# A change to a kernel

A Trainium2 kernel in Tile for eight cores. Each change is traced through the code before it is run; then its result is given, and at the end why.

## The inputs

From the reference program:

~~~python
kernel_name = 'mk_decoder_postln_d1_seqx_r4_24ba00'
~~~

The reference program's inputs, by name, type and shape, before any split over the cores:

~~~text
x: bfloat16 [8, 256, 256]
ctx_1024: bfloat16 [8, 256, 256]
L0_attn_W_kv: bfloat16 [256, 64]
L0_attn_g_kv: bfloat16 [64]
L0_attn_W_kdec: bfloat16 [64, 256]
L0_attn_W_vdec: bfloat16 [64, 256]
L0_attn_W_q: bfloat16 [256, 128]
L0_attn_W_qdec: bfloat16 [128, 256]
L0_attn_W_krope: bfloat16 [256, 512]
L0_attn_W_qrope: bfloat16 [128, 512]
L0_attn_W_o: bfloat16 [256, 256]
L0_xattn_W: bfloat16 [256, 256]
L0_xattn_b: bfloat16 [256]
L0_ffn_Wg: bfloat16 [256, 8]
L0_ffn_bg: bfloat16 [8]
L0_ffn_W1: bfloat16 [8, 256, 1024]
L0_ffn_b1: bfloat16 [8, 1024]
L0_ffn_W2: bfloat16 [8, 1024, 256]
L0_ffn_b2: bfloat16 [8, 256]
~~~

## The kernel

This version passes the check below.

~~~python
import numpy as np
import ml_dtypes
import concourse.bass as bass
import concourse.tile as tile
from concourse import mybir
BF = mybir.dt.bfloat16
F32 = mybir.dt.float32
F16 = mybir.dt.float16
I32 = mybir.dt.int32
U32 = mybir.dt.uint32
AF = mybir.ActivationFunctionType
OP = mybir.AluOpType
AX = mybir.AxisListType
ET = mybir.EngineType
CORES = ("core_a", "core_b", "hbm")
def input_shard_spec():
    return {"x": (CORES, None, None), "ctx_1024": (CORES, None, None)}
def _tables():
    inv = 1.0 / 10000.0 ** (np.arange(0, 32, 2, dtype=np.float32) / 32)
    fr = np.outer(np.arange(256, dtype=np.float32), inv)
    cos = np.cos(np.concatenate([fr, fr], -1)).T
    sin = np.sin(np.concatenate([fr, fr], -1)).T.copy()
    sin[:16] *= -1
    cos, sin = np.tile(cos, (4, 1)), np.tile(sin, (4, 1))
    rope = np.concatenate([np.concatenate([cos[:, u], cos[:, u], sin[:, u], sin[:, u]], 1)
                           for u in (slice(0, 128), slice(128, 256))], 1)
    lower = np.triu(np.ones((128, 128), np.float32), 1)
    par = (np.arange(128) // 16) % 2
    msk = np.stack([1 - par, par], 1).astype(np.float32)
    misc = np.concatenate([lower, np.ones((128, 128), np.float32), msk], 1)
    return [m.astype(ml_dtypes.bfloat16) for m in (np.eye(128, dtype=np.float32), rope, misc)]
def kernel(tc, ins, outs):
    nc = tc.nc
    PE, ACT, DVE, POOL, SP = nc.tensor, nc.scalar, nc.vector, nc.gpsimd, nc.sync
    ctx_ = []
    def open_(g):
        p = g.__enter__()
        ctx_.append(g)
        return p
    sb = open_(tc.sbuf_pool(name="sb", bufs=1))
    wk = open_(tc.sbuf_pool(name="wk", bufs=3))
    pb = open_(tc.psum_pool(name="pb", bufs=2))
    po = open_(tc.psum_pool(name="po", bufs=4))
    def big(dt=F32):
        return pb.tile([128, 2, 512] if dt == F32 else [128, 2, 1024], dt, tag="big", name="big")
    def small(dt=F32):
        return po.tile([128, 512] if dt == F32 else [128, 1024], dt, tag="small", name="small")
    c_id, c_rope, c_misc = [nc.inline_tensor(m, name="ctab%d" % i) for i, m in enumerate(_tables())]
    def load(eng, name, shape, src):
        t = sb.tile(shape, BF, name=name)
        eng.dma_start(out=t[:], in_=src)
        return t
    def kp(w):
        return ins[w].rearrange("(k p) n -> p k n", p=128)
    ACT.preload_act_table_set("natural_log_exp_and_others")
    x_sb = load(SP, "x_sb", [128, 2, 256], ins["x"][0].rearrange("(t p) d -> p t d", p=128))
    identt = load(ACT, "identt", [128, 128], c_id[:, :])
    wkv = load(SP, "wkv", [128, 2, 64], kp("L0_attn_W_kv"))
    wq = load(ACT, "wq", [128, 2, 128], kp("L0_attn_W_q"))
    wkr = load(SP, "wkr", [128, 2, 512], kp("L0_attn_W_krope"))
    wqr = load(ACT, "wqr", [128, 1, 512], kp("L0_attn_W_qrope"))
    misc = load(POOL, "misc", [128, 258], c_misc[:, :])
    gkv = load(POOL, "gkv", [64, 1], ins["L0_attn_g_kv"].rearrange("(p o) -> p o", o=1))
    rope = load(SP, "rope", [128, 2, 512], c_rope.rearrange("p (t n) -> p t n", t=2))
    wqd = load(POOL, "wqd", [128, 256], ins["L0_attn_W_qdec"][:, :])
    wkd = load(POOL, "wkd", [64, 256], ins["L0_attn_W_kdec"][:, :])
    wvd = load(SP, "wvd", [64, 256], ins["L0_attn_W_vdec"][:, :])
    c_sb = load(SP, "c_sb", [128, 2, 256], ins["ctx_1024"][0].rearrange("(t p) d -> p t d", p=128))
    wo = load(SP, "wo", [128, 2, 256], kp("L0_attn_W_o"))
    xw = load(SP, "xw", [128, 2, 256], kp("L0_xattn_W"))
    ident = identt[:]
    lower = misc[:, 0:128]
    ones = misc[:, 128:256]
    pmask = misc[:, 256:258]
    def padw(w, p, name):
        r = sb.tile([p, 16, 32], BF, name=name)
        POOL.memset(r[:], 0.0)
        POOL.tensor_copy(r[:, :, 0:16], w[:].rearrange("p (h i) -> p h i", i=16))
        return r
    epsk = sb.tile([128, 1], F32, name="epsk")
    POOL.memset(epsk[:], 1e-6)
    epsl = sb.tile([128, 1], F32, name="epsl")
    POOL.memset(epsl[:], 1e-5)
    wqdP = padw(wqd, 128, "wqdP")
    wkdP = padw(wkd, 64, "wkdP")
    vaug = sb.tile([128, 2, 16, 17], BF, name="vaug")
    POOL.memset(vaug[:, :, :, 16:17], 1.0)
    xb = load(POOL, "xb", [128, 256], ins["L0_xattn_b"][:].partition_broadcast(128))
    wg = load(POOL, "wg", [128, 2, 8], kp("L0_ffn_Wg"))
    bg = load(POOL, "bg", [128, 8], ins["L0_ffn_bg"][:].partition_broadcast(128))
    b2 = load(POOL, "b2", [8, 256], ins["L0_ffn_b2"][:, :])
    b1 = sb.tile([128, 128], BF, name="b1")
    POOL.memset(b1[:], 0.0)
    POOL.dma_start(out=b1[0:64, :], in_=ins["L0_ffn_b1"].rearrange("e (j f) -> (e j) f", f=128))
    caug = sb.tile([128, 2, 16, 17], BF, name="caug")
    POOL.memset(caug[:, :, :, 16:17], 1.0)
    POOL.tensor_copy(caug[:, :, :, 0:16], c_sb[:].rearrange("p t (h i) -> p t h i", i=16))
    iota5 = sb.tile([128, 512], F16, name="iota5")
    POOL.iota(iota5[:], [[1, 512]], base=0, channel_multiplier=0, allow_small_or_imprecise_dtypes=True)
    iota8 = sb.tile([128, 8], F32, name="iota8")
    POOL.iota(iota8[:], [[1, 8]], base=0, channel_multiplier=0, allow_small_or_imprecise_dtypes=True)
    w1 = sb.tile([128, 8, 2, 1024], BF, name="w1")
    w2 = sb.tile([128, 8, 8, 256], BF, name="w2")
    for e in range(8):
        SP.dma_start(out=w1[:, e], in_=ins["L0_ffn_W1"][e].rearrange("(k p) f -> p k f", p=128))
        SP.dma_start(out=w2[:, e], in_=ins["L0_ffn_W2"][e].rearrange("(j p) d -> p j d", p=128))
    def rot(w, k, name):
        r = sb.tile([128, k, 512], BF, name=name)
        wv = w[:].rearrange("p k (h s i) -> p (k h) s i", s=2, i=16)
        rv = r[:].rearrange("p k (h s i) -> p (k h) s i", s=2, i=16)
        DVE.tensor_copy(rv[:, :, 0, :], wv[:, :, 1, :])
        DVE.tensor_copy(rv[:, :, 1, :], wv[:, :, 0, :])
        return r
    def transposed(dst_of, src, evac, dt_cols=2):
        ps = small(BF)
        for k in range(2):
            PE.transpose(ps[:, k * 128:k * 128 + 128], src[:, k * 128:k * 128 + 128], ident)
        evac(dst_of, ps[:, 0:256].rearrange("p (k n) -> p k n", k=2))
    def vcopy(d, s):
        DVE.tensor_copy(d, s)
    def acopy(d, s):
        ACT.copy(d, s)
    xT = sb.tile([128, 2, 256], BF, name="xT")
    transposed(xT[:, :, 0:128], x_sb[:, 0], vcopy)
    transposed(xT[:, :, 128:256], x_sb[:, 1], acopy)
    pk = small()
    for k in range(2):
        PE.matmul(pk[0:64, 0:256], wkv[:, k], xT[:, k], start=(k == 0), stop=(k == 1))
    sq = sb.tile([64, 256], BF, name="sq")
    ACT.activation(sq[:], pk[0:64, 0:256], AF.Square)
    pq = small()
    for k in range(2):
        PE.matmul(pq[:, 0:256], wq[:, k], xT[:, k], start=(k == 0), stop=(k == 1))
    qcT = sb.tile([128, 256], BF, name="qcT")
    DVE.tensor_copy(qcT[:], pq[:, 0:256])
    wqrR = rot(wqr, 1, "wqrR")
    wkrR = rot(wkr, 2, "wkrR")
    pm = small()
    PE.matmul(pm[0:64, 0:256], ones[0:64, 0:64], sq[:], start=True, stop=True)
    lnr = sb.tile([64, 256], F32, name="lnr")
    ACT.activation(lnr[:], pm[0:64, 0:256], AF.Ln, bias=epsk[0:64], scale=1.0 / 64)
    rinv = sb.tile([64, 256], F32, name="rinv")
    ACT.activation(rinv[:], lnr[:], AF.Exp, scale=-0.5)
    kvT = sb.tile([64, 256], BF, name="kvT")
    DVE.scalar_tensor_tensor(kvT[:], pk[0:64, 0:256], gkv[:, 0:1], rinv[:], OP.mult, OP.mult)
    SC1 = float(1.0 / np.sqrt(48.0))
    qkR = [sb.tile([128, 4, 2, 128], BF, name="qkR%d" % t) for t in range(2)]
    qkC = [sb.tile([128, 4, 2, 128], BF, name="qkC%d" % t) for t in range(2)]
    def proj(t):
        ts = slice(t * 128, t * 128 + 128)
        for gp in range(2):
            ps = big()
            for gi in range(2):
                g = 2 * gp + gi
                gs = slice(g * 128, g * 128 + 128)
                for i, w in enumerate((wqr, wqrR)):
                    PE.matmul(ps[:, gi, i * 256:i * 256 + 128], w[:, 0, gs], qcT[:, ts], start=True, stop=True)
                for i, w in enumerate((wkr, wkrR)):
                    for k in range(2):
                        PE.matmul(ps[:, gi, i * 256 + 128:i * 256 + 256], w[:, k, gs], xT[:, k, ts], start=(k == 0), stop=(k == 1))
            tmp = wk.tile([128, 2, 512], BF, name="ropetmp")
            if gp == 1:
                raw = wk.tile([128, 2, 512], BF, name="roperaw")
                ACT.copy(raw[:], ps[:])
            else:
                raw = ps
            DVE.tensor_tensor(tmp[:], raw[:], rope[:, t].unsqueeze(1).to_broadcast([128, 2, 512]), OP.mult)
            DVE.tensor_tensor(qkR[t][:, 2 * gp:2 * gp + 2].rearrange("p g a n -> p g (a n)"),
                              tmp[:, :, 0:256], tmp[:, :, 256:512], OP.add)
        pc = big()
        for g in range(4):
            o = pc[:, g // 2, (g % 2) * 256:(g % 2) * 256 + 256]
            PE.matmul(o[:, 0:128], wqdP[:, 4 * g:4 * g + 4, :].rearrange("p h i -> p (h i)"), qcT[:, ts], start=True, stop=True)
            PE.matmul(o[:, 128:256], wkdP[:, 4 * g:4 * g + 4, :].rearrange("p h i -> p (h i)"), kvT[:, ts], start=True, stop=True)
        ACT.copy(qkC[t][:].rearrange("p (a b) c n -> p a (b c n)", a=2), pc[:])
        pv = small()
        PE.matmul(pv[:, 0:256], kvT[:, ts], wvd[:], start=True, stop=True)
        ACT.copy(vaug[:, t, :, 0:16], pv[:, 0:256].rearrange("p (h i) -> p h i", i=16))
    def self_scores(t, rp, gps):
        ps = big()
        nb = t + 1
        for gi, g in enumerate(gps):
            for kb in range(nb):
                c0 = (gi * nb + kb) * 128
                for src, first in ((qkC, True), (qkR, False)):
                    for ri in range(2):
                        r = 32 * (2 * rp + ri)
                        PE.matmul(ps[:, ri, c0:c0 + 128], src[kb][r:r + 32, g, 1, :], src[t][r:r + 32, g, 0, :],
                                  start=first, stop=not first)
        P = wk.tile([128, 2, 512], BF, name="P", bufs=4)
        ACT.activation(P[:], ps[:], AF.Exp, scale=SC1)
        pd = P[:].rearrange("p r (g b n) -> p (r g) b n", b=nb, n=128)[:, :, t, :]
        POOL.affine_select(pd, pd, [[0, 2 * len(gps)], [1, 128]], OP.is_ge, 0.0, base=0, channel_multiplier=-1)
        return P
    def self_av(t, o, rp, gps, P):
        nb = t + 1
        for gi, g in enumerate(gps):
            for ri in range(2):
                h = 4 * g + 2 * rp + ri
                for kb in range(nb):
                    c0 = (gi * nb + kb) * 128
                    PE.matmul(o[:, h * 17:h * 17 + 17], P[:, ri, c0:c0 + 128], vaug[:, kb, h, :], start=(kb == 0), stop=(kb == nb - 1))
    rec = sb.tile([128, 4, 16], F32, name="rec")
    def attn_out(t, which, o):
        ov = o[:, 0:272].rearrange("p (h i) -> p h i", i=17)
        rc = rec[:, 2 * which + t, :]
        DVE.reciprocal(rc.unsqueeze(2), ov[:, :, 16:17])
        att = wk.tile([128, 256], BF, name="att")
        DVE.tensor_tensor(att[:].rearrange("p (h i) -> p h i", i=16), ov[:, :, 0:16],
                          rc.unsqueeze(2).to_broadcast([128, 16, 16]), OP.mult)
        attT = wk.tile([128, 2, 128], BF, name="attT")
        transposed(attT[:], att[:], vcopy)
        return attT
    def layernorm(z, out):
        st = wk.tile([128, 6], F32, name="st")
        DVE.bn_stats(st[:], z)
        mv = wk.tile([128, 2], F32, name="mv")
        DVE.bn_aggr(mv[:], st[:])
        rs = wk.tile([128, 1], F32, name="rs")
        ACT.activation(rs[:], mv[:, 1:2], AF.Ln, bias=epsl[:], scale=1.0)
        rs2 = wk.tile([128, 1], F32, name="rs2")
        ACT.activation(rs2[:], rs[:], AF.Exp, scale=-0.5)
        DVE.tensor_scalar(out, z, mv[:, 0:1], rs2[:], OP.subtract, OP.mult)
    x1b = sb.tile([128, 2, 256], BF, name="x1b")
    x1T = sb.tile([128, 2, 256], BF, name="x1T")
    x2b = sb.tile([128, 2, 256], BF, name="x2b")
    x2T = sb.tile([128, 2, 256], BF, name="x2T")
    def post(t, which, o):
        attT = attn_out(t, which, o)
        w, res, dst, dstT = ((wo, x_sb, x1b, x1T), (xwT, x1b, x2b, x2T))[which]
        pz = small()
        PE.matmul(pz[:, 0:256], ident, res[:, t], start=True, stop=False)
        if which:
            PE.matmul(pz[:, 0:256], ident, xb[:], start=False, stop=False)
        for k in range(2):
            PE.matmul(pz[:, 0:256], attT[:, k], w[:, k], start=False, stop=(k == 1))
        layernorm(pz[:, 0:256], dst[:, t])
        transposed(dstT[:, :, t * 128:t * 128 + 128], dst[:, t], vcopy)
    def x_scores(t, g, rp):
        ps = big()
        for par in range(2):
            for kb in range(2):
                c0 = (par * 2 + kb) * 128
                for ri in range(2):
                    r = 32 * (2 * rp + ri)
                    PE.matmul(ps[:, ri, c0:c0 + 128], ctxM[par][r:r + 32, g, kb * 128:kb * 128 + 128],
                              x1T[r:r + 32, g, t * 128:t * 128 + 128], start=True, stop=True)
        P = wk.tile([128, 2, 512], BF, name="P", bufs=4)
        ACT.activation(P[:], ps[:], AF.Exp, scale=0.25)
        return P
    def x_av(t, o, g, rp, P):
        for ri in range(2):
            for par in range(2):
                h = 8 * g + 2 * (2 * rp + ri) + par
                for kb in range(2):
                    c0 = (par * 2 + kb) * 128
                    PE.matmul(o[:, h * 17:h * 17 + 17], P[:, ri, c0:c0 + 128], caug[:, kb, h, :], start=(kb == 0), stop=(kb == 1))
    ctxM = [sb.tile([128, 2, 256], BF, name="ctxM%d" % i) for i in range(2)]
    pm32 = sb.tile([128, 2], F32, name="pm32")
    xwT = sb.tile([128, 2, 256], BF, name="xwT")
    b2T = sb.tile([128, 2, 8], F32, name="b2T")
    def prep_ctx():
        DVE.tensor_copy(pm32[:], pmask)
        for t in range(2):
            def evac(d, s):
                for i in range(2):
                    DVE.tensor_scalar(ctxM[i][:, :, t * 128:t * 128 + 128], s, pm32[:, i:i + 1], None, OP.mult)
            transposed(None, c_sb[:, t], evac)
    def prep_misc():
        for t in range(2):
            transposed(xwT[:, :, t * 128:t * 128 + 128], xw[:, t], vcopy)
        pbt = small(BF)
        for k in range(2):
            PE.transpose(pbt[:, k * 8:k * 8 + 8], b2[:, k * 128:k * 128 + 128], ident[0:8, 0:8])
        DVE.tensor_copy(b2T[:], pbt[:, 0:16].rearrange("p (k e) -> p k e", k=2))
    proj(0)
    P0 = [self_scores(0, rp, range(4)) for rp in range(2)]
    proj(1)
    o0 = small()
    for rp in range(2):
        self_av(0, o0, rp, range(4), P0[rp])
    prep_ctx()
    o1 = small()
    prev = None
    jobs = [(rp, (2 * gp, 2 * gp + 1)) for gp in range(2) for rp in range(2)]
    for i, (rp, gps) in enumerate(jobs):
        P = self_scores(1, rp, gps)
        if prev:
            self_av(1, o1, *prev)
        prev = (rp, gps, P)
        if i == 0:
            post(0, 0, o0)
            prep_misc()
    self_av(1, o1, *prev)
    for t in range(2):
        o = small()
        prev = None
        for i, (g, rp) in enumerate([(g, rp) for g in range(2) for rp in range(2)]):
            P = x_scores(t, g, rp)
            if t == 0 and i == 0:
                post(0 + 1, 0, o1)
            if prev:
                x_av(t, o, *prev)
            prev = (g, rp, P)
        x_av(t, o, *prev)
        post(t, 1, o)
    pg = small()
    for t in range(2):
        for k in range(2):
            PE.matmul(pg[:, t * 8:t * 8 + 8], x2T[:, k, t * 128:t * 128 + 128], wg[:, k], start=(k == 0), stop=(k == 1))
    lg = sb.tile([128, 2, 8], F32, name="lg")
    DVE.tensor_tensor(lg[:], pg[:, 0:16].rearrange("p (t e) -> p t e", t=2),
                      bg[:].unsqueeze(1).to_broadcast([128, 2, 8]), OP.add)
    mx = sb.tile([128, 2, 8], F32, name="mx")
    ix = sb.tile([128, 2, 8], U32, name="ix")
    for t in range(2):
        DVE.max(mx[:, t], lg[:, t])
        DVE.max_index(ix[:, t], mx[:, t], lg[:, t])
    ixf = sb.tile([128, 2, 2, 1], F32, name="ixf")
    DVE.tensor_copy(ixf[:], ix[:, :, 0:2].unsqueeze(3))
    oh = sb.tile([128, 4, 2, 8], BF, name="oh")
    ixb = ixf[:].rearrange("p t r o -> p (t r) o").to_broadcast([128, 4, 8])
    i8b = iota8[:].unsqueeze(1).to_broadcast([128, 4, 8])
    DVE.tensor_tensor(oh[:, :, 0], i8b, ixb, OP.is_equal)
    DVE.tensor_tensor(oh[:, :, 1], i8b, ixb, OP.is_gt)
    pr = small()
    for i in range(4):
        PE.matmul(pr[:, 0:16], ones, oh[:, i].rearrange("p a e -> p (a e)"), start=(i == 0), stop=(i == 3))
    for i in range(2):
        PE.matmul(pr[:, 16:24], lower, oh[:, i, 0], start=(i == 0), stop=(i == 1))
    for i in range(4):
        PE.matmul(pr[:, 24:32], ones if i < 2 else lower, oh[:, i, 0], start=(i == 0), stop=(i == 3))
    cnt = sb.tile([128, 16], F32, name="cnt")
    DVE.tensor_copy(cnt[:], pr[:, 0:16])
    cnti = sb.tile([1, 16], I32, name="cnti")
    DVE.tensor_scalar(cnti[:, 0:8], cnt[0:1, 0:8], 1.0, None, OP.max)
    DVE.tensor_copy(cnti[:, 8:16], cnt[0:1, 8:16])
    pos = sb.tile([128, 2, 8], F32, name="pos")
    DVE.tensor_tensor(pos[:], pr[:, 16:32].rearrange("p (t e) -> p t e", t=2),
                      cnt[:, 8:16].unsqueeze(1).to_broadcast([128, 2, 8]), OP.add)
    psel = sb.tile([128, 2, 2, 8], F32, name="psel")
    for t in range(2):
        DVE.tensor_tensor(psel[:, t], oh[:, 2 * t:2 * t + 2, 0, :], pos[:, t].unsqueeze(1).to_broadcast([128, 2, 8]), OP.mult)
    pp = sb.tile([128, 2, 2], F32, name="pp")
    DVE.tensor_reduce(pp[:], psel[:], AX.X, OP.add)
    dl = sb.tile([128, 2], F32, name="dl")
    DVE.tensor_tensor(dl[:], mx[:, :, 1], mx[:, :, 0], OP.subtract)
    wts = sb.tile([128, 2, 2], F32, name="wts")
    ee = sb.tile([128, 2], F32, name="ee")
    ACT.activation(ee[:], dl[:], AF.Exp)
    junk = sb.tile([128, 2], F32, name="junk")
    ACT.activation(junk[:], ee[:], AF.Gelu)
    e1 = sb.tile([128, 2], F32, name="e1")
    DVE.tensor_scalar(e1[:], ee[:], 1.0, None, OP.add)
    DVE.reciprocal(wts[:, 0], e1[:])
    DVE.tensor_tensor(wts[:, 1], wts[:, 0], ee[:], OP.mult)
    G = sb.tile([128, 2, 512], BF, name="G")
    T = sb.tile([128, 2, 512], BF, name="T")
    for t in range(2):
        a0 = wk.tile([128, 512], BF, name="a0")
        DVE.tensor_scalar(a0[:], iota5[:], pp[:, t, 0:1], None, OP.is_equal)
        DVE.scalar_tensor_tensor(G[:, t], iota5[:], pp[:, t, 1:2], a0[:], OP.is_equal, OP.add)
    xg = sb.tile([128, 2, 768], BF, name="xg")
    POOL.memset(xg[:, :, 512:768], 0.0)
    px = big()
    for k in range(2):
        for t in range(2):
            PE.matmul(px[:, k], x2b[:, t, k * 128:k * 128 + 128], G[:, t], start=(t == 0), stop=(t == 1))
    DVE.tensor_copy(xg[:, 0, 0:512], px[:, 0])
    ACT.copy(xg[:, 1, 0:512], px[:, 1])
    engs = [ET.PE, ET.Activation, ET.DVE]
    _, nreg = nc.values_load_multi_w_load_instructions(
        cnti[0:1, 0:8], engines=engs, min_val=1, max_val=256,
        skip_runtime_bounds_check_because="counts of tokens per expert")
    _, oreg = nc.values_load_multi_w_load_instructions(
        cnti[0:1, 8:16], engines=[ET.DVE], min_val=0, max_val=512,
        skip_runtime_bounds_check_because="prefix sums of counts")
    ye = [sb.tile([128, 2, 256], BF, name="ye%d" % i) for i in range(2)]
    for y in ye:
        POOL.memset(y[:], 0.0)
    yT = sb.tile([128, 2, 768], BF, name="yT")
    hT = [sb.tile([128, 8, 256], BF, name="hT%d" % i) for i in range(2)]
    def mm1(e):
        n = nreg[e]
        s0, s1, s2 = (PE.shape_register(3 * e + i) for i in range(3))
        PE.move_shape([s0, s1, s2], [[(1, n)], [(0, n), (1, 2)], [(1, n), (256, 2)]])
        xe = xes[e]
        sa = ACT.shape_register(e)
        ACT.move_shape([sa], [[(1, n), (256, 4)]])
        for jh in range(2):
            ps = big()
            pv = ps[:].rearrange("p b (j n) -> p (b j) n", n=256)
            for b in range(2):
                c0 = e * 8 + jh * 4 + b * 2
                rhs = ident[:, c0:c0 + 2].unsqueeze(2).to_broadcast([128, 2, 256])
                PE.matmul(pv[:, 2 * b:2 * b + 2, :].shape_from_register(s2), b1[:], rhs.shape_from_register(s1),
                          start=True, stop=False)
                for jj in range(2):
                    j = jh * 4 + b * 2 + jj
                    for k in range(2):
                        PE.matmul(pv[:, 2 * b + jj, :].shape_from_register(s0), w1[:, e, k, j * 128:j * 128 + 128],
                                  xe[:, k, :].shape_from_register(s0),
                                  start=False, stop=(k == 1 and jj == 1))
            ACT.activation(hT[e % 2][:, jh * 4:jh * 4 + 4, :].shape_from_register(sa),
                           pv.shape_from_register(sa), AF.Gelu)
    def mm2(e):
        s0 = PE.shape_register(3 * e)
        sd = DVE.shape_register(e)
        DVE.move_shape([sd], [[(1, nreg[e])]])
        ps = small()
        for dt in range(2):
            for j in range(8):
                PE.matmul(ps[:, dt * 256:dt * 256 + 256].shape_from_register(s0), w2[:, e, j, dt * 128:dt * 128 + 128],
                          hT[e % 2][:, j, :].shape_from_register(s0), start=(j == 0), stop=(j == 7))
        for dt in range(2):
            DVE.tensor_scalar(ye[e % 2][:, dt, :].shape_from_register(sd),
                              ps[:, dt * 256:dt * 256 + 256].shape_from_register(sd),
                              b2T[:, dt, e:e + 1], None, OP.add)
        DVE.tensor_copy(yT[:, :, bass.ds(oreg[e], 256)], ye[e % 2][:])
    xes = [sb.tile([128, 2, 256], BF, name="xe%d" % e) for e in range(8)]
    with tc.manual_schedule(engines={ET.PE, ET.Activation, ET.DVE}):
        for e in range(8):
            DVE.tensor_copy(xes[e][:], xg[:, :, bass.ds(oreg[e], 256)])
        for t in range(2):
            t0 = wk.tile([128, 512], BF, name="t0")
            t1 = wk.tile([128, 512], BF, name="t1")
            DVE.tensor_scalar(t0[:], iota5[:], pp[:, t, 0:1], wts[:, 0, t:t + 1], OP.is_equal, OP.mult)
            DVE.tensor_scalar(t1[:], iota5[:], pp[:, t, 1:2], wts[:, 1, t:t + 1], OP.is_equal, OP.mult)
            DVE.tensor_tensor(T[:, t], t0[:], t1[:], OP.add)
        mm1(0)
        TT = sb.tile([128, 4, 256], BF, name="TT")
        for s in range(4):
            pt = small(BF)
            for t in range(2):
                PE.transpose(pt[:, t * 128:t * 128 + 128], T[:, t, s * 128:s * 128 + 128], ident)
            DVE.tensor_copy(TT[:, s], pt[:, 0:256])
        for e in range(1, 8):
            mm1(e)
            mm2(e - 1)
        mm2(7)
        ACT.preload_act_table_set("natural_log_exp_and_others")
    ys = sb.tile([128, 4, 256], BF, name="ys")
    py = big(BF)
    for s in range(4):
        for dt in range(2):
            PE.transpose(py[:, 0, s * 256 + dt * 128:s * 256 + dt * 128 + 128], yT[:, dt, s * 128:s * 128 + 128], ident)
    DVE.tensor_copy(ys[:], py[:, 0].rearrange("p (s n) -> p s n", s=4))
    mine = [sb.tile([128, 256], BF, name="mine%d" % t) for t in range(2)]
    every = [sb.tile([128, 8, 256], BF, name="every%d" % t) for t in range(2)]
    with tc.collective(replica_groups=[list(range(8))], shared_outs=[e[:] for e in every], sems=2) as cc:
        recv = cc.sems
        for t in range(2):
            pz = small()
            PE.matmul(pz[:, 0:256], ident, x2b[:, t], start=True, stop=False)
            for s in range(4):
                PE.matmul(pz[:, 0:256], TT[:, s, t * 128:t * 128 + 128], ys[:, s], start=False, stop=(s == 3))
            layernorm(pz[:, 0:256], mine[t][:])
            cc.remote_dma_broadcast_einops(every[t][:], mine[t][:], remote_sem=recv[t], repeat="R p f -> S p R f")
        for t in range(2):
            cc.wait_inc(recv[t], 16, acquire=[every[t][:]])
            SP.dma_start(out=outs[0].rearrange("b (t p) d -> t p b d", p=128)[t], in_=every[t][:])
    for g in reversed(ctx_):
        g.__exit__(None, None, None)
~~~

## The check

Each version is built for the chip and then run in the instruction-level simulator with its race detector on. The run must end, and the outputs must be finite and agree with the reference within bounds. A version can fail by a data race, a semaphore race, a deadlock, NaN or inf, wrong values, a read of memory that it has not written, or a refusal by the build. The simulator fills memory that was never written with NaN and refuses most reads of bytes that still belong to an earlier tile. Tile gives a tile its slot at its first write; tiles of one tag take their slots in the order in which the code first writes them, while other ready work may be reordered; a deadlock over slots is found when the kernel is built. The race detector takes semaphore waits and drains, with what follows from them, as order. Queue order serves between TensorE's matmuls and transposes, except in the row-tile case below; on another engine it does not order a compute instruction's write after an earlier compute instruction's read, whatever the distance. It also counts as data races, when nothing orders them, two engines on one PSUM bank and 32-partition quadrant, reads included; two matmuls from different row tiles of one tiling mode into one bank and quadrant; and two Pool instructions in which different Q7 cores both read or both write the same 16 partitions, the cores being counted from each operand's start partition. A wait on an engine's compute instruction covers its earlier compute instructions. Most reads of SBUF or PSUM bytes last written under another tensor's name are refused, padding included.

## Change 1, to the kernel above

~~~diff
--- before.py
+++ after.py
@@ -22,13 +22,10 @@
     sin = np.sin(np.concatenate([fr, fr], -1)).T.copy()
     sin[:16] *= -1
     cos, sin = np.tile(cos, (4, 1)), np.tile(sin, (4, 1))
-    rope = np.concatenate([np.concatenate([cos[:, u], cos[:, u], sin[:, u], sin[:, u]], 1)
-                           for u in (slice(0, 128), slice(128, 256))], 1)
-    lower = np.triu(np.ones((128, 128), np.float32), 1)
+    rope = np.concatenate([cos, sin], 1).reshape(128, 2, 2, 128).transpose(0, 2, 1, 3).reshape(128, 512)
     par = (np.arange(128) // 16) % 2
     msk = np.stack([1 - par, par], 1).astype(np.float32)
-    misc = np.concatenate([lower, np.ones((128, 128), np.float32), msk], 1)
-    return [m.astype(ml_dtypes.bfloat16) for m in (np.eye(128, dtype=np.float32), rope, misc)]
+    return [m.astype(ml_dtypes.bfloat16) for m in (rope, msk)]
 def kernel(tc, ins, outs):
     nc = tc.nc
     PE, ACT, DVE, POOL, SP = nc.tensor, nc.scalar, nc.vector, nc.gpsimd, nc.sync
@@ -45,73 +42,67 @@
         return pb.tile([128, 2, 512] if dt == F32 else [128, 2, 1024], dt, tag="big", name="big")
     def small(dt=F32):
         return po.tile([128, 512] if dt == F32 else [128, 1024], dt, tag="small", name="small")
-    c_id, c_rope, c_misc = [nc.inline_tensor(m, name="ctab%d" % i) for i, m in enumerate(_tables())]
+    c_rope, c_misc = [nc.inline_tensor(m, name="ctab%d" % i) for i, m in enumerate(_tables())]
     def load(eng, name, shape, src):
         t = sb.tile(shape, BF, name=name)
         eng.dma_start(out=t[:], in_=src)
         return t
     def kp(w):
         return ins[w].rearrange("(k p) n -> p k n", p=128)
+    sched = tc.manual_schedule()
+    sched.__enter__()
     ACT.preload_act_table_set("natural_log_exp_and_others")
+    wz = sb.tile([128, 512], BF, name="wz")
+    DVE.memset(wz[:], 0.0)
+    onest = sb.tile([128, 128], BF, name="onest")
+    DVE.memset(onest[:], 1.0)
+    identt = sb.tile([128, 128], BF, name="identt")
+    lowert = sb.tile([128, 128], BF, name="lowert")
+    ident, lower, ones = identt[:], lowert[:], onest[:]
+    POOL.affine_select(ident, ones, [[-1, 128]], OP.is_equal, 0.0, base=0, channel_multiplier=1)
     x_sb = load(SP, "x_sb", [128, 2, 256], ins["x"][0].rearrange("(t p) d -> p t d", p=128))
-    identt = load(ACT, "identt", [128, 128], c_id[:, :])
     wkv = load(SP, "wkv", [128, 2, 64], kp("L0_attn_W_kv"))
-    wq = load(ACT, "wq", [128, 2, 128], kp("L0_attn_W_q"))
+    wq = load(SP, "wq", [128, 2, 128], kp("L0_attn_W_q"))
+    wqr = load(SP, "wqr", [128, 1, 512], kp("L0_attn_W_qrope"))
     wkr = load(SP, "wkr", [128, 2, 512], kp("L0_attn_W_krope"))
-    wqr = load(ACT, "wqr", [128, 1, 512], kp("L0_attn_W_qrope"))
-    misc = load(POOL, "misc", [128, 258], c_misc[:, :])
     gkv = load(POOL, "gkv", [64, 1], ins["L0_attn_g_kv"].rearrange("(p o) -> p o", o=1))
-    rope = load(SP, "rope", [128, 2, 512], c_rope.rearrange("p (t n) -> p t n", t=2))
     wqd = load(POOL, "wqd", [128, 256], ins["L0_attn_W_qdec"][:, :])
     wkd = load(POOL, "wkd", [64, 256], ins["L0_attn_W_kdec"][:, :])
+    rope = load(SP, "rope", [128, 2, 2, 128], c_rope.rearrange("p (t c n) -> p t c n", t=2, c=2))
     wvd = load(SP, "wvd", [64, 256], ins["L0_attn_W_vdec"][:, :])
     c_sb = load(SP, "c_sb", [128, 2, 256], ins["ctx_1024"][0].rearrange("(t p) d -> p t d", p=128))
     wo = load(SP, "wo", [128, 2, 256], kp("L0_attn_W_o"))
     xw = load(SP, "xw", [128, 2, 256], kp("L0_xattn_W"))
-    ident = identt[:]
-    lower = misc[:, 0:128]
-    ones = misc[:, 128:256]
-    pmask = misc[:, 256:258]
-    def padw(w, p, name):
-        r = sb.tile([p, 16, 32], BF, name=name)
-        POOL.memset(r[:], 0.0)
-        POOL.tensor_copy(r[:, :, 0:16], w[:].rearrange("p (h i) -> p h i", i=16))
-        return r
     epsk = sb.tile([128, 1], F32, name="epsk")
-    POOL.memset(epsk[:], 1e-6)
+    DVE.memset(epsk[:], 1e-6)
     epsl = sb.tile([128, 1], F32, name="epsl")
-    POOL.memset(epsl[:], 1e-5)
-    wqdP = padw(wqd, 128, "wqdP")
-    wkdP = padw(wkd, 64, "wkdP")
+    DVE.memset(epsl[:], 1e-5)
     vaug = sb.tile([128, 2, 16, 17], BF, name="vaug")
-    POOL.memset(vaug[:, :, :, 16:17], 1.0)
-    xb = load(POOL, "xb", [128, 256], ins["L0_xattn_b"][:].partition_broadcast(128))
-    wg = load(POOL, "wg", [128, 2, 8], kp("L0_ffn_Wg"))
-    bg = load(POOL, "bg", [128, 8], ins["L0_ffn_bg"][:].partition_broadcast(128))
-    b2 = load(POOL, "b2", [8, 256], ins["L0_ffn_b2"][:, :])
+    DVE.memset(vaug[:, :, :, 16:17], 1.0)
+    caug = sb.tile([128, 2, 16, 17], BF, name="caug")
+    DVE.memset(caug[:, :, :, 16:17], 1.0)
     b1 = sb.tile([128, 128], BF, name="b1")
-    POOL.memset(b1[:], 0.0)
-    POOL.dma_start(out=b1[0:64, :], in_=ins["L0_ffn_b1"].rearrange("e (j f) -> (e j) f", f=128))
-    caug = sb.tile([128, 2, 16, 17], BF, name="caug")
-    POOL.memset(caug[:, :, :, 16:17], 1.0)
-    POOL.tensor_copy(caug[:, :, :, 0:16], c_sb[:].rearrange("p t (h i) -> p t h i", i=16))
-    iota5 = sb.tile([128, 512], F16, name="iota5")
-    POOL.iota(iota5[:], [[1, 512]], base=0, channel_multiplier=0, allow_small_or_imprecise_dtypes=True)
-    iota8 = sb.tile([128, 8], F32, name="iota8")
-    POOL.iota(iota8[:], [[1, 8]], base=0, channel_multiplier=0, allow_small_or_imprecise_dtypes=True)
+    DVE.memset(b1[:], 0.0)
+    wqdP = sb.tile([128, 16, 32], BF, name="wqdP")
+    wkdP = sb.tile([64, 16, 32], BF, name="wkdP")
+    DVE.memset(wqdP[:], 0.0)
+    DVE.memset(wkdP[:], 0.0)
+    POOL.tensor_copy(wqdP[:, :, 0:16], wqd[:].rearrange("p (h i) -> p h i", i=16))
+    POOL.tensor_copy(wkdP[:, :, 0:16], wkd[:].rearrange("p (h i) -> p h i", i=16))
+    misc = load(POOL, "misc", [128, 2], c_misc[:, :])
     w1 = sb.tile([128, 8, 2, 1024], BF, name="w1")
     w2 = sb.tile([128, 8, 8, 256], BF, name="w2")
     for e in range(8):
         SP.dma_start(out=w1[:, e], in_=ins["L0_ffn_W1"][e].rearrange("(k p) f -> p k f", p=128))
         SP.dma_start(out=w2[:, e], in_=ins["L0_ffn_W2"][e].rearrange("(j p) d -> p j d", p=128))
-    def rot(w, k, name):
-        r = sb.tile([128, k, 512], BF, name=name)
-        wv = w[:].rearrange("p k (h s i) -> p (k h) s i", s=2, i=16)
-        rv = r[:].rearrange("p k (h s i) -> p (k h) s i", s=2, i=16)
-        DVE.tensor_copy(rv[:, :, 0, :], wv[:, :, 1, :])
-        DVE.tensor_copy(rv[:, :, 1, :], wv[:, :, 0, :])
+    def pool_late_loads():
+        r = [load(POOL, "xb", [128, 256], ins["L0_xattn_b"][:].partition_broadcast(128)),
+             load(POOL, "wg", [128, 2, 8], kp("L0_ffn_Wg")),
+             load(POOL, "bg", [128, 8], ins["L0_ffn_bg"][:].partition_broadcast(128)),
+             load(POOL, "b2", [8, 256], ins["L0_ffn_b2"][:, :])]
+        POOL.dma_start(out=b1[0:64, :], in_=ins["L0_ffn_b1"].rearrange("e (j f) -> (e j) f", f=128))
         return r
-    def transposed(dst_of, src, evac, dt_cols=2):
+    def transposed(dst_of, src, evac):
         ps = small(BF)
         for k in range(2):
             PE.transpose(ps[:, k * 128:k * 128 + 128], src[:, k * 128:k * 128 + 128], ident)
@@ -121,64 +112,68 @@
     def acopy(d, s):
         ACT.copy(d, s)
     xT = sb.tile([128, 2, 256], BF, name="xT")
-    transposed(xT[:, :, 0:128], x_sb[:, 0], vcopy)
-    transposed(xT[:, :, 128:256], x_sb[:, 1], acopy)
-    pk = small()
+    pw = big()
+    for i in range(6):
+        PE.matmul(pw[:, i % 2], wz[:, 0:128], wz[:], start=True, stop=True)
+    transposed(xT[:, :, 0:128], x_sb[:, 0], acopy)
+    transposed(xT[:, :, 128:256], x_sb[:, 1], vcopy)
+    pqk = big()
     for k in range(2):
-        PE.matmul(pk[0:64, 0:256], wkv[:, k], xT[:, k], start=(k == 0), stop=(k == 1))
+        PE.matmul(pqk[0:64, 1, 0:256], wkv[:, k], xT[:, k], start=(k == 0), stop=(k == 1))
+    for k in range(2):
+        PE.matmul(pqk[:, 0, 0:256], wq[:, k], xT[:, k], start=(k == 0), stop=(k == 1))
+    pk = pqk[0:64, 1, 0:256]
     sq = sb.tile([64, 256], BF, name="sq")
-    ACT.activation(sq[:], pk[0:64, 0:256], AF.Square)
-    pq = small()
-    for k in range(2):
-        PE.matmul(pq[:, 0:256], wq[:, k], xT[:, k], start=(k == 0), stop=(k == 1))
+    ACT.activation(sq[:], pk, AF.Square)
     qcT = sb.tile([128, 256], BF, name="qcT")
-    DVE.tensor_copy(qcT[:], pq[:, 0:256])
-    wqrR = rot(wqr, 1, "wqrR")
-    wkrR = rot(wkr, 2, "wkrR")
-    pm = small()
-    PE.matmul(pm[0:64, 0:256], ones[0:64, 0:64], sq[:], start=True, stop=True)
+    DVE.tensor_copy(qcT[:], pqk[:, 0, 0:256])
+    pm = big()
+    PE.matmul(pm[0:64, 0, 0:256], ones[0:64, 0:64], sq[:], start=True, stop=True)
     lnr = sb.tile([64, 256], F32, name="lnr")
-    ACT.activation(lnr[:], pm[0:64, 0:256], AF.Ln, bias=epsk[0:64], scale=1.0 / 64)
+    ACT.activation(lnr[:], pm[0:64, 0, 0:256], AF.Ln, bias=epsk[0:64], scale=1.0 / 64)
     rinv = sb.tile([64, 256], F32, name="rinv")
     ACT.activation(rinv[:], lnr[:], AF.Exp, scale=-0.5)
     kvT = sb.tile([64, 256], BF, name="kvT")
-    DVE.scalar_tensor_tensor(kvT[:], pk[0:64, 0:256], gkv[:, 0:1], rinv[:], OP.mult, OP.mult)
     SC1 = float(1.0 / np.sqrt(48.0))
     qkR = [sb.tile([128, 4, 2, 128], BF, name="qkR%d" % t) for t in range(2)]
     qkC = [sb.tile([128, 4, 2, 128], BF, name="qkC%d" % t) for t in range(2)]
-    def proj(t):
+    def rotcols(w, k, g):
+        return w[:, k, g * 128:g * 128 + 128].rearrange("p (h s i) -> p h s i", s=2, i=16)[:, :, ::-1, :]
+    def unit(t, g, via_act):
         ts = slice(t * 128, t * 128 + 128)
-        for gp in range(2):
-            ps = big()
-            for gi in range(2):
-                g = 2 * gp + gi
-                gs = slice(g * 128, g * 128 + 128)
-                for i, w in enumerate((wqr, wqrR)):
-                    PE.matmul(ps[:, gi, i * 256:i * 256 + 128], w[:, 0, gs], qcT[:, ts], start=True, stop=True)
-                for i, w in enumerate((wkr, wkrR)):
-                    for k in range(2):
-                        PE.matmul(ps[:, gi, i * 256 + 128:i * 256 + 256], w[:, k, gs], xT[:, k, ts], start=(k == 0), stop=(k == 1))
-            tmp = wk.tile([128, 2, 512], BF, name="ropetmp")
-            if gp == 1:
-                raw = wk.tile([128, 2, 512], BF, name="roperaw")
-                ACT.copy(raw[:], ps[:])
-            else:
-                raw = ps
-            DVE.tensor_tensor(tmp[:], raw[:], rope[:, t].unsqueeze(1).to_broadcast([128, 2, 512]), OP.mult)
-            DVE.tensor_tensor(qkR[t][:, 2 * gp:2 * gp + 2].rearrange("p g a n -> p g (a n)"),
-                              tmp[:, :, 0:256], tmp[:, :, 256:512], OP.add)
-        pc = big()
-        for g in range(4):
-            o = pc[:, g // 2, (g % 2) * 256:(g % 2) * 256 + 256]
+        gs = slice(g * 128, g * 128 + 128)
+        ps = small()
+        for i in range(2):
+            for k in range(2):
+                PE.matmul(ps[:, i * 256 + 128:i * 256 + 256], rotcols(wkr, k, g) if i else wkr[:, k, gs], xT[:, k, ts],
+                          start=(k == 0), stop=(k == 1))
+        for i in range(2):
+            PE.matmul(ps[:, i * 256:i * 256 + 128], rotcols(wqr, 0, g) if i else wqr[:, 0, gs], qcT[:, ts], start=True, stop=True)
+        raw = ps
+        if via_act:
+            raw = wk.tile([128, 512], BF, name="roperaw")
+            ACT.copy(raw[:], ps[:])
+        tmp = wk.tile([128, 512], BF, name="ropetmp")
+        DVE.tensor_tensor(tmp[:].rearrange("p (c a n) -> p c a n", c=2, a=2), raw[:].rearrange("p (c a n) -> p c a n", c=2, a=2),
+                          rope[:, t].unsqueeze(2).to_broadcast([128, 2, 2, 128]), OP.mult)
+        DVE.tensor_tensor(qkR[t][:, g].rearrange("p a n -> p (a n)"), tmp[:, 0:256], tmp[:, 256:512], OP.add)
+    def content(t, gp):
+        ts = slice(t * 128, t * 128 + 128)
+        pc = small()
+        for gi in range(2):
+            g = 2 * gp + gi
+            o = pc[:, gi * 256:gi * 256 + 256]
             PE.matmul(o[:, 0:128], wqdP[:, 4 * g:4 * g + 4, :].rearrange("p h i -> p (h i)"), qcT[:, ts], start=True, stop=True)
             PE.matmul(o[:, 128:256], wkdP[:, 4 * g:4 * g + 4, :].rearrange("p h i -> p (h i)"), kvT[:, ts], start=True, stop=True)
-        ACT.copy(qkC[t][:].rearrange("p (a b) c n -> p a (b c n)", a=2), pc[:])
+        ACT.copy(qkC[t][:, 2 * gp:2 * gp + 2].rearrange("p b c n -> p (b c n)"), pc[:])
+    def values(t):
         pv = small()
-        PE.matmul(pv[:, 0:256], kvT[:, ts], wvd[:], start=True, stop=True)
+        PE.matmul(pv[:, 0:256], kvT[:, t * 128:t * 128 + 128], wvd[:], start=True, stop=True)
         ACT.copy(vaug[:, t, :, 0:16], pv[:, 0:256].rearrange("p (h i) -> p h i", i=16))
     def self_scores(t, rp, gps):
         ps = big()
         nb = t + 1
+        w = 128 * nb * len(gps)
         for gi, g in enumerate(gps):
             for kb in range(nb):
                 c0 = (gi * nb + kb) * 128
@@ -187,55 +182,64 @@
                         r = 32 * (2 * rp + ri)
                         PE.matmul(ps[:, ri, c0:c0 + 128], src[kb][r:r + 32, g, 1, :], src[t][r:r + 32, g, 0, :],
                                   start=first, stop=not first)
-        P = wk.tile([128, 2, 512], BF, name="P", bufs=4)
-        ACT.activation(P[:], ps[:], AF.Exp, scale=SC1)
-        pd = P[:].rearrange("p r (g b n) -> p (r g) b n", b=nb, n=128)[:, :, t, :]
-        POOL.affine_select(pd, pd, [[0, 2 * len(gps)], [1, 128]], OP.is_ge, 0.0, base=0, channel_multiplier=-1)
+        P = wk.tile([128, 2, 512], BF, name="P", bufs=6)
+        ACT.activation(P[:, :, 0:w], ps[:, :, 0:w], AF.Exp, scale=SC1)
+        for ri in range(2):
+            pd = P[:, ri, 0:w].rearrange("p (g b n) -> p g b n", b=nb, n=128)[:, :, t, :]
+            POOL.affine_select(pd, pd, [[0, len(gps)], [1, 128]], OP.is_ge, 0.0, base=0, channel_multiplier=-1)
         return P
     def self_av(t, o, rp, gps, P):
         nb = t + 1
-        for gi, g in enumerate(gps):
-            for ri in range(2):
+        for ri in range(2):
+            for gi, g in enumerate(gps):
                 h = 4 * g + 2 * rp + ri
                 for kb in range(nb):
                     c0 = (gi * nb + kb) * 128
                     PE.matmul(o[:, h * 17:h * 17 + 17], P[:, ri, c0:c0 + 128], vaug[:, kb, h, :], start=(kb == 0), stop=(kb == nb - 1))
     rec = sb.tile([128, 4, 16], F32, name="rec")
-    def attn_out(t, which, o):
+    x1b = sb.tile([128, 2, 256], BF, name="x1b")
+    x1T = sb.tile([128, 2, 256], BF, name="x1T")
+    x2b = sb.tile([128, 2, 256], BF, name="x2b")
+    x2T = sb.tile([128, 2, 256], BF, name="x2T")
+    def ln_stats(z):
+        st = wk.tile([128, 6], F32, name="st")
+        DVE.bn_stats(st[:], z)
+        mv = wk.tile([128, 2], F32, name="mv")
+        DVE.bn_aggr(mv[:], st[:])
+        return mv
+    def ln_rstd(mv):
+        rs = wk.tile([128, 1], F32, name="rs")
+        ACT.activation(rs[:], mv[:, 1:2], AF.Ln, bias=epsl[:], scale=1.0)
+        rs2 = wk.tile([128, 1], F32, name="rs2")
+        ACT.activation(rs2[:], rs[:], AF.Exp, scale=-0.5)
+        return rs2
+    def ln_apply(out, z, mv, rs2):
+        DVE.tensor_scalar(out, z, mv[:, 0:1], rs2[:], OP.subtract, OP.mult)
+    def post(t, which, o):
+        w, res, dst, dstT = ((wo, x_sb, x1b, x1T), (xwT, x1b, x2b, x2T))[which]
+        pz = small()
+        PE.matmul(pz[:, 0:256], ident, res[:, t], start=True, stop=False)
+        if which:
+            PE.matmul(pz[:, 0:256], ident, xb[:], start=False, stop=False)
         ov = o[:, 0:272].rearrange("p (h i) -> p h i", i=17)
         rc = rec[:, 2 * which + t, :]
         DVE.reciprocal(rc.unsqueeze(2), ov[:, :, 16:17])
         att = wk.tile([128, 256], BF, name="att")
         DVE.tensor_tensor(att[:].rearrange("p (h i) -> p h i", i=16), ov[:, :, 0:16],
                           rc.unsqueeze(2).to_broadcast([128, 16, 16]), OP.mult)
+        yield
         attT = wk.tile([128, 2, 128], BF, name="attT")
         transposed(attT[:], att[:], vcopy)
-        return attT
-    def layernorm(z, out):
-        st = wk.tile([128, 6], F32, name="st")
-        DVE.bn_stats(st[:], z)
-        mv = wk.tile([128, 2], F32, name="mv")
-        DVE.bn_aggr(mv[:], st[:])
-        rs = wk.tile([128, 1], F32, name="rs")
-        ACT.activation(rs[:], mv[:, 1:2], AF.Ln, bias=epsl[:], scale=1.0)
-        rs2 = wk.tile([128, 1], F32, name="rs2")
-        ACT.activation(rs2[:], rs[:], AF.Exp, scale=-0.5)
-        DVE.tensor_scalar(out, z, mv[:, 0:1], rs2[:], OP.subtract, OP.mult)
-    x1b = sb.tile([128, 2, 256], BF, name="x1b")
-    x1T = sb.tile([128, 2, 256], BF, name="x1T")
-    x2b = sb.tile([128, 2, 256], BF, name="x2b")
-    x2T = sb.tile([128, 2, 256], BF, name="x2T")
-    def post(t, which, o):
-        attT = attn_out(t, which, o)
-        w, res, dst, dstT = ((wo, x_sb, x1b, x1T), (xwT, x1b, x2b, x2T))[which]
-        pz = small()
-        PE.matmul(pz[:, 0:256], ident, res[:, t], start=True, stop=False)
-        if which:
-            PE.matmul(pz[:, 0:256], ident, xb[:], start=False, stop=False)
+        yield
         for k in range(2):
             PE.matmul(pz[:, 0:256], attT[:, k], w[:, k], start=False, stop=(k == 1))
-        layernorm(pz[:, 0:256], dst[:, t])
+        mv = ln_stats(pz[:, 0:256])
+        yield
+        rs2 = ln_rstd(mv)
+        ln_apply(dst[:, t], pz[:, 0:256], mv, rs2)
+        yield
         transposed(dstT[:, :, t * 128:t * 128 + 128], dst[:, t], vcopy)
+        yield
     def x_scores(t, g, rp):
         ps = big()
         for par in range(2):
@@ -245,7 +249,7 @@
                     r = 32 * (2 * rp + ri)
                     PE.matmul(ps[:, ri, c0:c0 + 128], ctxM[par][r:r + 32, g, kb * 128:kb * 128 + 128],
                               x1T[r:r + 32, g, t * 128:t * 128 + 128], start=True, stop=True)
-        P = wk.tile([128, 2, 512], BF, name="P", bufs=4)
+        P = wk.tile([128, 2, 512], BF, name="P", bufs=6)
         ACT.activation(P[:], ps[:], AF.Exp, scale=0.25)
         return P
     def x_av(t, o, g, rp, P):
@@ -260,7 +264,7 @@
     xwT = sb.tile([128, 2, 256], BF, name="xwT")
     b2T = sb.tile([128, 2, 8], F32, name="b2T")
     def prep_ctx():
-        DVE.tensor_copy(pm32[:], pmask)
+        DVE.tensor_copy(pm32[:], misc[:])
         for t in range(2):
             def evac(d, s):
                 for i in range(2):
@@ -273,37 +277,88 @@
         for k in range(2):
             PE.transpose(pbt[:, k * 8:k * 8 + 8], b2[:, k * 128:k * 128 + 128], ident[0:8, 0:8])
         DVE.tensor_copy(b2T[:], pbt[:, 0:16].rearrange("p (k e) -> p k e", k=2))
-    proj(0)
-    P0 = [self_scores(0, rp, range(4)) for rp in range(2)]
-    proj(1)
+    G01, G23 = (0, 1), (2, 3)
+    unit(0, 0, False)
+    DVE.scalar_tensor_tensor(kvT[:], pk, gkv[:, 0:1], rinv[:], OP.mult, OP.mult)
+    unit(0, 1, True)
+    content(0, 0)
+    unit(0, 2, False)
+    P0 = [(rp, G01, self_scores(0, rp, G01)) for rp in range(2)]
+    unit(0, 3, True)
+    content(0, 1)
+    values(0)
+    P0 += [(rp, G23, self_scores(0, rp, G23)) for rp in range(2)]
+    unit(1, 0, False)
+    unit(1, 1, True)
+    content(1, 0)
+    values(1)
+    xb, wg, bg, b2 = pool_late_loads()
+    POOL.affine_select(lower, ones, [[1, 128]], OP.is_gt, 0.0, base=0, channel_multiplier=-1)
+    POOL.tensor_copy(caug[:, :, :, 0:16], c_sb[:].rearrange("p t (h i) -> p t h i", i=16))
+    P1 = [(0, G01, self_scores(1, 0, G01))]
+    unit(1, 2, False)
+    unit(1, 3, True)
+    content(1, 1)
     o0 = small()
-    for rp in range(2):
-        self_av(0, o0, rp, range(4), P0[rp])
+    for a in P0:
+        self_av(0, o0, *a)
+    P1 += [(1, G01, self_scores(1, 1, G01))]
+    p00 = post(0, 0, o0)
+    next(p00)
     prep_ctx()
+    next(p00)
+    P1 += [(0, G23, self_scores(1, 0, G23))]
+    next(p00)
     o1 = small()
-    prev = None
-    jobs = [(rp, (2 * gp, 2 * gp + 1)) for gp in range(2) for rp in range(2)]
-    for i, (rp, gps) in enumerate(jobs):
-        P = self_scores(1, rp, gps)
-        if prev:
-            self_av(1, o1, *prev)
-        prev = (rp, gps, P)
-        if i == 0:
-            post(0, 0, o0)
-            prep_misc()
-    self_av(1, o1, *prev)
-    for t in range(2):
-        o = small()
-        prev = None
-        for i, (g, rp) in enumerate([(g, rp) for g in range(2) for rp in range(2)]):
-            P = x_scores(t, g, rp)
-            if t == 0 and i == 0:
-                post(0 + 1, 0, o1)
-            if prev:
-                x_av(t, o, *prev)
-            prev = (g, rp, P)
-        x_av(t, o, *prev)
-        post(t, 1, o)
+    self_av(1, o1, *P1[0])
+    self_av(1, o1, *P1[1])
+    prep_misc()
+    P1 += [(1, G23, self_scores(1, 1, G23))]
+    next(p00)
+    self_av(1, o1, *P1[2])
+    next(p00)
+    jobs = [(g, rp) for g in range(2) for rp in range(2)]
+    X0 = [jobs[0] + (x_scores(0, *jobs[0]),)]
+    self_av(1, o1, *P1[3])
+    p01 = post(1, 0, o1)
+    next(p01)
+    X0 += [jobs[1] + (x_scores(0, *jobs[1]),)]
+    next(p01)
+    q0 = small()
+    x_av(0, q0, *X0[0])
+    next(p01)
+    X0 += [jobs[2] + (x_scores(0, *jobs[2]),)]
+    x_av(0, q0, *X0[1])
+    next(p01)
+    X0 += [jobs[3] + (x_scores(0, *jobs[3]),)]
+    x_av(0, q0, *X0[2])
+    next(p01)
+    X1 = [jobs[0] + (x_scores(1, *jobs[0]),)]
+    x_av(0, q0, *X0[3])
+    p10 = post(0, 1, q0)
+    next(p10)
+    X1 += [jobs[1] + (x_scores(1, *jobs[1]),)]
+    next(p10)
+    q1 = small()
+    x_av(1, q1, *X1[0])
+    next(p10)
+    X1 += [jobs[2] + (x_scores(1, *jobs[2]),)]
+    x_av(1, q1, *X1[1])
+    next(p10)
+    X1 += [jobs[3] + (x_scores(1, *jobs[3]),)]
+    x_av(1, q1, *X1[2])
+    next(p10)
+    x_av(1, q1, *X1[3])
+    iota5 = sb.tile([128, 512], F16, name="iota5")
+    POOL.iota(iota5[:], [[1, 512]], base=0, channel_multiplier=0, allow_small_or_imprecise_dtypes=True)
+    iota8 = sb.tile([128, 8], F32, name="iota8")
+    POOL.iota(iota8[:], [[1, 8]], base=0, channel_multiplier=0, allow_small_or_imprecise_dtypes=True)
+    for _ in post(1, 1, q1):
+        pass
+    sched.__exit__(None, None, None)
+    def layernorm(z, out):
+        mv = ln_stats(z)
+        ln_apply(out, z, mv, ln_rstd(mv))
     pg = small()
     for t in range(2):
         for k in range(2):
~~~

### Trace

1. The diff, hunk by hunk.
- `_tables`: returns `(rope, msk)`; rope becomes (t, c, n); identity, lower and ones leave.
- Head: `sched = tc.manual_schedule()` is entered; `wz`, `onest`, `identt`, `lowert` are made on chip; q loads go to SP; pads and memsets go to DVE; five POOL loads move into `pool_late_loads`; `rot` goes.
- Projections: `pw`, `pqk`, `pm` use tag `big`; `proj` splits into `unit`, `content`, `values` on tag `small`; `rotcols` replaces the rotated copies.
- Scores: the exp covers `0:w`; the mask runs per `ri`; tag `P` goes from 4 to 6 slots.
- `post` becomes a generator; `layernorm` splits in three.
- The main sequence is rewritten by hand, up to `sched.__exit__`.

2. Table values. `np.concatenate([cos, sin], 1)` is [128, 512], column c*256 + t*128 + n. After reshape and transpose the order is (t, c, n), and the load splits `p (t c n)` the same way. In `unit`, `ps` column i*256 + a*128 + n has i=0 plain, i=1 rotated, a=0 query, a=1 key. `rope[:, t].unsqueeze(2)` broadcasts over a, so cos meets plain and sin meets rotated. The sum of `tmp[:, 0:256]` and `tmp[:, 256:512]` is [q | k], as `qkR[t][:, g]` needs. Agrees with the old layout.

3. On-chip constants. For `ident` the value is p - n, `OP.is_equal` keeps the ones on the diagonal and fills 0. For `lower` it is n - p, `OP.is_gt`, hence 1 where n > p: `np.triu(..., 1)`. `onest` is written by DVE before POOL reads it. Both outputs are SBUF, legal for POOL. `lowert` is written well before its use at `PE.matmul(pr[:, 16:24], lower, ...)`.

4. `rotcols`. A 128-column slice is viewed as h=4, s=2, i=16 and `[:, :, ::-1, :]` reverses s. For h=0 the columns come as 16..31, 0..15, which is what `rot` copied. Is it a legal stationary operand? The partition stays dim 0; the later dims have steps 32, -16, 1, three free dims plus the partition. The SBUF page of the Trainium skill describes operands as a start address and step/count pairs in a 4-D layout, so it fits, and its largest step is small. Whether the builder's slicing accepts a negative step, and a stationary with several free dims, is not visible in the printed lines. This remains a small build risk.

5. PSUM in the start. `pw` writes two full banks, 512 fp32 each. `pqk` puts key data in bank 1, partitions 0 to 63, and query data in bank 0. ACT reads bank 1 (Square) and DVE reads bank 0 (`qcT`). Later DVE reads bank 1 for `kvT`: could it collide with Square? `kvT` needs `rinv`, which comes from Exp, Ln, `pm`, `sq`; that chain follows Square. Ordered. `pm` may reuse `pw`'s slot: it needs `sq`, and so earlier PE work is over. `pw` has no reader, so its slot frees after its matmuls.

6. Accumulation groups. In `unit`, four groups share one bank, each finished before the next `start`: columns 128:256 (k=0,1), 384:512 (k=0,1), then 0:128 and 256:384. The skill's PSUM page says `first_mm` clears bits, not data; no group is open when another starts. In `post`, `pz` stays open over yields: ident with start=True, later `attT` with start=False. Does another matmul hit that bank meanwhile? `pz` holds its own one-bank slot until `ln_apply`, and every other tile is in another bank. Closed.

7. Score shapes. t=0, two groups: nb=1, w=256; matmuls write c0 = 0, 128 in each `ri`; the exp reads 0:256; `self_av` reads up to 256. t=1: nb=2, w=512; c0 = 0, 128, 256, 384. All bytes read are written. The mask keeps n - p >= 0 on block t only, over patterns [[0,2],[1,128]], matching `pd` [128, 2, 128]. For each `ri` bank one row tile r = 32*(2*rp+ri) writes; reuse of the `big` slot with another rp comes after the ACT read of it.

8. Under the manual order, are operands ready in program order? DVE runs unit(0,0), then `kvT`; ACT has Square, Ln, Exp earlier, PE has `pm` earlier. `content(0, 0)` then has `kvT`. P0 on G01 needs g=0,1 of `qkR[0]` and `qkC[0]`: units (0,0), (0,1), content(0,0). G23 follows unit(0,2), unit(0,3), content(0,1). P1[0] follows units (1,0), (1,1), content(1,0); G23 of t=1 follows content(1,1). `self_av` for t=0 follows `values(0)`, for t=1 `values(1)`. `prep_ctx` precedes x_scores; `caug`'s POOL copy precedes x_av.

9. Generators. `post` yields five times: att, attT, stats, apply, dstT. p00 gets next: one, then one, one, then one after prep_misc and P1[3], one before X0[0]: five, so `x1T` t=0 exists for X0. p01: five, the last before X1[0]. p10: five. `post(1, 1, q1)` is run to the end. `xb` and `b2` are bound by `pool_late_loads()` before the first use in `post` with which=1 and in `prep_misc`.

10. Tag `P`, 6 slots. First writes: four P0 tiles (1 to 4), P1[0] (5), P0 read by `self_av(0, ...)`, P1[1] (6). Tile 7 (P1[2]) takes a slot of P0, already read earlier on PE. Tile 9 (X0[0]) also finds P0's slots free; tile 11 (X0[2]) comes after P1[0] was read. No wait points forward.

11. Tag `small`, 4 slots. o0 and `pz` are held; the two `prep_ctx` tiles take the others. The `att` op frees o0 before the attT transpose. Next o1 is held with `pz`; xwT's two tiles and `pbt` go through the remaining two slots, freed by DVE copies that precede nothing blocked. After apply, `pz` frees; x1T's transpose has three slots. Would strict rotation give that transpose o1's slot, while o1's last `self_av` follows it on PE? The counts o1, xwT, xwT, pbt, x1T make it the fourth after o1, so a rotating allocator would deadlock. Tile allocates from a free pool, so a freed slot serves instead. In p01, o1, `pz`, attT, q0 peak at or below four, as o1 frees at `att`; p10 with q1 is alike. `big` has two slots, each read by the ACT exp just issued.

12. POOL order. `affine_select` for P0 waits on ACT exp, whose inputs do not need late loads. `xb`, `wg`, `b2` are wanted only later. No cycle. POOL instructions start at partition 0, so core k meets its own 16 partitions each time. `b1` is zeroed by DVE before POOL's DMA; Tile tracks that.

13. Space. Added: `wz` 1 KiB, `onest` and `lowert` 0.25 each, two `P` slots 4 KiB. Removed: wqrR 1, wkrR 2, half of three `ropetmp` and three `roperaw` (6 KiB), rope 1 KiB. Net no growth. Removed names (`c_id`, `pmask`, `wqrR`, `padw`) are unused in what remains; `layernorm` is redefined before the collective.

14. Weighing. No definite fault is found. The riskiest new access is o1 held in `small` across five further first writes, closed by the free-pool allocation and `ln_apply` freeing `pz`. Next is the reversed stationary operand, whose pattern is within the operand form. The forecast is a pass, with residual risk at the build for `rotcols` and for slots.

Verdict before the run: it passes the check (chance of passing: 75 in 100).

### Result

The version was refused by the build.

~~~text
AssertionError: matmul: the stationary operand (lhsT) lowers to [[1024, 128], [32, 4], [-16, 2], [1, 16]], which must be a [K, M] pattern with exactly one free dimension (got 4 dims including the partition dim); slice or rearrange lhsT so its free dims merge (the compiler back end: "RHS AP can only have one free dimension")
~~~

## Trying a fix

The message refuses a matmul's stationary operand because it has three free dimensions where exactly one is allowed. `[1024, 128]` is the partition dimension of `wkr`, whose row is 2 * 512 = 1024 elements. `[32, 4]`, `[-16, 2]`, `[1, 16]` are h, reversed s and i from the new `rotcols`. Steps 32, -16 and 1 cannot merge, so `rotcols(wkr, k, g)` is the first call met in `unit`; `rotcols(wqr, 0, g)` has the same slip. A repair can supply the swapped halves as contiguous columns. Since the order differs inside each 32-column head, slicing alone cannot do it. Two DVE copies per weight, written once where `rotcols` stood, serve every unit. The other stationary operands have one free dimension, `wqdP` and `wkdP` after their merge.

~~~diff
--- before.py
+++ after.py
@@ -138,6 +138,13 @@
     qkR = [sb.tile([128, 4, 2, 128], BF, name="qkR%d" % t) for t in range(2)]
     qkC = [sb.tile([128, 4, 2, 128], BF, name="qkC%d" % t) for t in range(2)]
-    def rotcols(w, k, g):
-        return w[:, k, g * 128:g * 128 + 128].rearrange("p (h s i) -> p h s i", s=2, i=16)[:, :, ::-1, :]
+    def rot(w, k, name):
+        r = sb.tile([128, k, 512], BF, name=name)
+        wv = w[:].rearrange("p k (h s i) -> p (k h) s i", s=2, i=16)
+        rv = r[:].rearrange("p k (h s i) -> p (k h) s i", s=2, i=16)
+        DVE.tensor_copy(rv[:, :, 0, :], wv[:, :, 1, :])
+        DVE.tensor_copy(rv[:, :, 1, :], wv[:, :, 0, :])
+        return r
+    wkrR = rot(wkr, 2, "wkrR")
+    wqrR = rot(wqr, 1, "wqrR")
     def unit(t, g, via_act):
         ts = slice(t * 128, t * 128 + 128)
@@ -146,8 +153,8 @@
         for i in range(2):
             for k in range(2):
-                PE.matmul(ps[:, i * 256 + 128:i * 256 + 256], rotcols(wkr, k, g) if i else wkr[:, k, gs], xT[:, k, ts],
+                PE.matmul(ps[:, i * 256 + 128:i * 256 + 256], (wkrR if i else wkr)[:, k, gs], xT[:, k, ts],
                           start=(k == 0), stop=(k == 1))
         for i in range(2):
-            PE.matmul(ps[:, i * 256:i * 256 + 128], rotcols(wqr, 0, g) if i else wqr[:, 0, gs], qcT[:, ts], start=True, stop=True)
+            PE.matmul(ps[:, i * 256:i * 256 + 128], (wqrR if i else wqr)[:, 0, gs], qcT[:, ts], start=True, stop=True)
         raw = ps
         if via_act:
~~~

Every slice `[:, k, gs]` is now 128 contiguous columns, one free dimension, holding the values the passing kernel used. The copies stand on DVE after `qcT` and before `unit(0, 0)`, and wait only for the weight loads, so the manual order gains no cycle. They add 3 KiB per partition, which fits. The build stopped early, so a slot or ordering fault in the later hand-written sequence may still show; the counts for `small`, `big` and `P` argue against one. Chance of passing: 80 in 100.

The patched version passed the check.

The run confirms that contiguous `wkrR` and `wqrR` cure the fault, and the check found no slot or ordering fault behind it; the patched version was not run on a chip. Both operands were mended together, so no run tested either hunk alone. The patch gives up one part of the change, rotation without copies: four DVE copies and 3 KiB per partition return, and `kvT` now stands behind the copies in DVE's order.

## Why change 1 failed

The deciding rule comes from the build's message: a stationary operand is a [K, M] pattern with exactly one free dimension. Without `perf_mode=DoubleRow`, several dimensions in the source are allowed only where they merge into one step. Without the reversal h, s and i would merge into one run of 128 columns; `[:, :, ::-1, :]` breaks that run. Before the change `rot` did the swap in memory, so `unit`'s predecessor `proj` took plain slices.

On a chip. The build refuses this version, so no program exists and nothing reaches a chip.

The trace in hindsight. Step 4 reached the deciding line and derived "three free dims plus the partition", then closed it on the wrong rule: "so it fits". The 4-D layout is the general form of an operand; a stationary operand is held to less. The step also left "a stationary with several free dims" open as "a small build risk", and step 14 repeated that the pattern "is within the operand form".

Before the run, the code gave a hint: every other stationary operand is a plain slice or, as `wqdP[:, 4 * g:4 * g + 4, :].rearrange("p h i -> p (h i)")`, is merged to one free dimension, and the removed `rot` paid four DVE copies to get such slices.

Step 1 says that the pads go to DVE. Only their memsets do; the two `POOL.tensor_copy` calls that fill `wqdP` and `wkdP` stay on POOL. Step 11 raised slot order and closed it; the patch leaves those lines unchanged, and they passed.

To carry over. When a change makes a view, such as a reversed or permuted one, the stationary operand of a matmul without `perf_mode=DoubleRow`, check whether the view's free dimensions merge into one step; if they do not, the build refuses it.
